# A change to a kernel

A Trainium2 kernel in raw Bass. Each change is traced through the code before it is run; then its result is given, and at the end why.

## The inputs

From the reference program:

~~~python
kernel_name = 'mk_vit_tower_d1_tok_img768_r4_5d4c5c'
~~~

The reference program's inputs, by name, type and shape:

~~~text
x: float32 [16, 3, 112, 112]
L0_tok_conv1_w: float32 [64, 3, 3, 3]
L0_tok_conv1_b: float32 [64]
L0_tok_gn1_g: float32 [64]
L0_tok_gn1_b: float32 [64]
L0_tok_rconv1_w: float32 [64, 64, 3, 3]
L0_tok_rconv1_b: float32 [64]
L0_tok_gn2_g: float32 [64]
L0_tok_gn2_b: float32 [64]
L0_tok_rconv2_w: float32 [64, 64, 3, 3]
L0_tok_rconv2_b: float32 [64]
L0_tok_proj_w: float32 [192, 64, 16, 16]
L0_tok_proj_b: float32 [192]
L0_tok_row_emb: float32 [256, 192]
L0_tok_col_emb: float32 [256, 192]
L0_attn_Wqkv: float32 [192, 576]
L0_attn_bqkv: float32 [576]
L0_attn_Wproj: float32 [192, 192]
L0_attn_bproj: float32 [192]
L0_ffn_gumbel_weights: float32 [3]
L0_ffn_n1l_g: float32 [192]
L0_ffn_n1l_b: float32 [192]
L0_ffn_n1s_g: float32 [192]
L0_ffn_n1s_b: float32 [192]
L0_ffn_w_qkv: float32 [192, 576]
L0_ffn_w_proj: float32 [192, 192]
L0_ffn_b_proj: float32 [192]
L0_ffn_n2l_g: float32 [192]
L0_ffn_n2l_b: float32 [192]
L0_ffn_n2s_g: float32 [192]
L0_ffn_n2s_b: float32 [192]
L0_ffn_w_fc1: float32 [192, 768]
L0_ffn_b_fc1: float32 [768]
L0_ffn_w_fc2: float32 [768, 192]
L0_ffn_b_fc2: float32 [192]
~~~

## The kernel

This version passes the check below. Parts that the changes do not touch are left out, as marked.

~~~python
import concourse.bass as bass
from concourse import mybir
from contextlib import ExitStack
import itertools
import numpy as np
F32, F16 = mybir.dt.float32, mybir.dt.float16
ALU, ACT = mybir.AluOpType, mybir.ActivationFunctionType
B, C, P, CH, E = 16, 3, 16, 64, 192
HP = 7
ROWS = B * HP
NPAT = ROWS * HP
SL, WD = 9, 18
PAD = SL * WD
HALF = 8 * P
U = 8
Q = 4
UNITS = NPAT // U
GU = 14
GROUPS = UNITS // GU
G = GU * U
FU = E // U
RUN = (U - 1) * PAD + 8 * WD + P
PLANE = (NPAT + 3 * U + 1) * PAD
KC = 108
WS = 64.0
EPS = 1e-5
TR, TP = 55, 64
DENSE = SL * P
NCH = 12
CHN = [11] * 8 + [10] * 4
CHS = [sum(CHN[:c]) for c in range(NCH)]
WCH = 12
LAST = (0, 8, 24, 50, 76, 102, 128)
W_READY = 14
HB = U * PAD + WD
MID = 48
STORES = 3 + 18 + 8
MEANS_AT, CONV1_AT = 10, 13
class Chain:
    def __init__(self, eng, sem, base):
        self.eng, self.sem, self.at = eng, sem, base
    def did(self, ins):
        ins.then_inc(self.sem, 1)
        self.at = self.at + 1
    def wait(self):
        self.eng.wait_ge(self.sem, self.at)
def build_front(nc, a, emb, xs, ts, wrd):
    scr = nc.dram_tensor("x_planes", (18, PLANE), F16)
    wlod = nc.dram_tensor("w_lo", (128, HALF * E), F16)
    with ExitStack() as ctx:
        def sb(name, shape, dt=F32):
            return ctx.enter_context(nc.sbuf_tensor("sb_" + name, shape, dt))
        def sem(name):
            return ctx.enter_context(nc.semaphore(name))
        WALL = (HALF + 2 * WCH) * E
        TOT = WALL + 4 * G * HALF
# ... lines 57 to 88 left out
        COL = 9 * DENSE
# ... lines 90 to 93 left out
        WR = C * P * P
# ... lines 95 to 116 left out
        rc = [[ctx.enter_context(nc.psum_tensor(f"rc{i}{q}", [128, 512], F32)) for q in range(2)] for i in range(2)]
        c1 = [ctx.enter_context(nc.psum_tensor(f"c1_{q}", [128, 512], F32)) for q in range(2)]
        pj = ctx.enter_context(nc.psum_tensor("pj", [128, 512], F32))
        st = ctx.enter_context(nc.psum_tensor("st", [128, 512], F32))
# ... lines 121 to 147 left out
        def over_groups(eng, group):
            group(0, 0, True)
            with eng.Fori(0, (GROUPS - 1) // 2) as i:
                group(2 * i + 1, 1, False)
                group(2 * i + 2, 0, False)
        def slot2(j, p, q, old):
            return (2 * GU + 2 * p + q - 3) * Q if old else j * U * 2 + (2 * p + q - 3) * Q
        def over_units(eng, g, pair, first):
            pair(g * GU, 0, first)
            with eng.Fori(1, GU // 2) as j:
                pair(g * GU + 2 * j, j, False)
# ... lines 159 to 167 left out
            def load_proj(n, p):
                sp.dma_start(stage[p], a["proj"][:, bass.ds(n * (U * DENSE), U * DENSE)]).then_inc(s_pld[p], 16)
# ... lines 170 to 176 left out
            def double_proj(n):
                p = n % 2
                sp.wait_ge(s_psh, n + 1)
                if n >= 2:
                    sp.wait_ge(s_tps, n - 1)
                for row, half in ((0, 0), (1, 1), (0, 1), (1, 0)):
                    sp.dma_start(acts[p][64 * half:64 * half + 64, row, 0:U * PAD],
                                 hfull[64 * row:64 * row + 64, :]).then_inc(s_fdup, 16)
            def store_t(n):
                p = n % 2
                sp.wait_ge(s_tev, 3 * n + 3)
                for h in range(2):
                    sp.dma_start(bass.AP(tensor=ts.tensor, offset=n * (U * TR * DENSE) + h * (Q * TR * DENSE),
                                         ap=[[DENSE, TR], [TR * DENSE, Q], [1, DENSE]]),
                                 tev[p][TP * h:TP * h + TR, :, :]).then_inc(s_ts[p], 16)
            def store_piece(m):
                if m < C:
                    if m == 0:
                        sp.wait_ge(s_xch, 42)
                    sp.dma_start(xs.rearrange("(r w) (c n) -> r c w n", w=7, c=C)[:, m], xt[:, m]).then_inc(s_scr, 16)
                else:
                    k, q = (m - C) // 6, (m - C) % 6
                    if k == 0:
                        sp.wait_ge(s_xhl, 13)
                    sp.dma_start(bass.AP(tensor=scr, offset=(6 * k + q) * PLANE, ap=[[7 * PAD, ROWS], [1, 7 * PAD]]),
                                 xhl[:, 6 * (k % 2) + q, :]).then_inc(s_scr, 16)
# ... lines 203 to 219 left out
            def load_im(u, p):
                for up in range(2):
                    sp.dma_start(im[p][54 * up:54 * up + 54, 0:RUN],
                                 bass.AP(tensor=scr, offset=u * (U * PAD) + up * WD,
                                         ap=[[1, 3], [PLANE, 18], [1, RUN]])).then_inc(s_im[p], 16)
# ... lines 225 to 232 left out
            def double(k, p, q):
                sp.wait_ge(s_sp1h, k + 1)
                for row, half in ((0, 0), (0, 1), (1, 1), (1, 0)):
                    sp.dma_start(acts[p][64 * half:64 * half + 64, row, q * Q * PAD + WD:(q + 1) * Q * PAD],
                                 hst[q][64 * row:64 * row + 64, WD:Q * PAD]).then_inc(s_dup[p][q], 16)
            def store_tokens(lo):
                sp.dma_start(emb[bass.ds(lo, 64), :], tok[0:64, :]).then_inc(s_emb, 16)
                sp.dma_start(emb[bass.ds(lo + 64, G - 64), :], tok[128 - (G - 64):128, :]).then_inc(s_emb, 16)
            def load_chunk(g, c):
                sp.wait_ge(s_pc, (g - 1) * NCH + c + 1)
                sp.dma_start(wlo[:, c % 2, 0:CHN[c], :].rearrange("p n e -> p (n e)"),
                             wlod.ap()[:, CHS[c] * E:(CHS[c] + CHN[c]) * E]).then_inc(s_wch[c % 2], 16)
# ... lines 245 to 264 left out
            def load_colour(m):
                c, half = m // 2, m % 2
                if m >= 2:
                    sp.wait_ge(s_tcd, m - 1)
                for e in range(2):
                    n = 27 * half + 9 * c
                    sp.dma_start(tc_[m % 2][e].rearrange("p t s x -> p (t s x)"),
                                 ts[e * (E // 2):(e + 1) * (E // 2), n:n + 9, :].rearrange("e t n -> e (t n)")
                                 ).then_inc(s_tc[m % 2], 16)
            def load_low(i):
                sp.dma_start(b1[:, LAST[i] * E:LAST[i + 1] * E],
                             wlod.ap()[:, LAST[i] * E:LAST[i + 1] * E]).then_inc(s_wl[i], 16)
# ... lines 277 to 334 left out
            def pair(u0, j, first):
                for p in range(2):
                    for q in range(2):
                        norm(2 * (u0 + p) + q + 3, 1 - q)
# ... lines 339 to 352 left out
            def proj_hi(i, p, wait=True):
                n = 2 * i + p
                act.wait_ge(s_pld[p], 16 * (i + 1))
                if wait:
                    act.wait_ge(s_psp, n)
                    act.wait_ge(s_fdup, 64 * n)
                nc.scalar.activation(hfull[:, :].rearrange("p (r x) -> p r x", x=WD * Q)[:, :, Q:(P + 1) * Q],
                                     stage[p].rearrange("p (r x) -> p r x", x=P * Q), ACT.Copy, scale=WS).then_inc(s_psh, 1)
# ... lines 361 to 386 left out
            def gelu1(k, q, guard=True):
                act.wait_ge(s_sh, k + 1)
                if guard:
                    act.wait_ge(s_sp1, k - 1)
                for m in range(Q):
                    ins = nc.scalar.activation(g1f[:, q * Q + m, :], c1[q][:, m * HALF:(m + 1) * HALF], ACT.Gelu,
                                               bias=gsh[q][:, m:m + 1], scale=gsc[q][:, m:m + 1])
                ins.then_inc(s_g1, 1)
            def gelu2_at(u, q, p):
                act.wait_ge(s_sh, 2 * u + q + 5)
                act.wait_ge(s_sp2, 2 * u + q + 1)
                for m in range(Q):
                    ins = nc.scalar.activation(g2f[:, q * Q + m, :], rc[p][q][:, m * HALF:(m + 1) * HALF], ACT.Gelu,
                                               bias=gsh[q][:, Q + m:Q + m + 1],
                                               scale=gsc[q][:, Q + m:Q + m + 1])
                ins.then_inc(s_g2, 1)
            def hi2(u, q, buf, slot):
                act.wait_ge(s_g2, 2 * u + q + 5)
                nc.scalar.activation(g2[buf][:, 0, bass.ds(slot, Q), :], g2f[:, q * Q:q * Q + Q, :],
                                     ACT.Copy).then_inc(s_sp2h, 1)
            def group(g, b, first):
                def pair(u0, j, first, head):
                    for p in range(2):
                        u = u0 + p
                        for q in range(2):
                            if not (first and 2 * p + q < 3):
                                if head and 2 * p + q == 3:
                                    act.wait_ge(s_pj, 1 if first else g)
                                uu, qq, pp = (u - 2, 1, p) if q == 0 else (u - 1, 0, 1 - p)
                                gelu2_at(uu, qq, pp)
                                old = head and 2 * p + q < 3
                                hi2(uu, qq, 1 - b if old else b, slot2(j, p, q, old))
                            gelu1(2 * u + 2 + q, q)
# ... lines 420 to 435 left out
            def run(gen, count=None):
                last = None
                for k, last in enumerate(gen):
                    if count is not None and k + 1 == count:
                        break
                return last
            def pairs(out, buf, q):
                def rows(k, slot, m):
                    return bass.AP(tensor=buf, offset=k * HB + (q * Q * SL + slot) * WD + m,
                                   ap=[[3 * HB, 128], [PAD, Q], [WD, 8], [1, P]])
                low = ((rwl[:, 3 * 2 + m, :], rows(2, 1, m), rwl[:, m, :], rows(2, 1, m)) for m in range(3))
                edge = ((rwl[:, 3 * 3 + m, :], rows(2, 2, m), rwl[:, 3 + m, :], rows(2, 0, m)) for m in range(3))
                odd, even = ((1, 1), (0, 1), (1, 2)), ((0, 0), (1, 1), (0, 1))
                high = ((rwd[:, 3 * ky + m, :], rows(*odd[ky], m), rwd[:, 3 * ky + m, :], rows(*even[ky], m))
                        for ky in (1, 2, 0) for m in range(3))
                for n, (w_odd, x_odd, w_even, x_even) in enumerate(itertools.chain(low, edge, high)):
                    nc.tensor.matmul(out[0:CH, :], w_odd, x_odd, start=(n == 0), stop=(n == 14))
                    yield nc.tensor.matmul(out[CH:128, :], w_even, x_even, start=(n == 0), stop=(n == 14))
            def fold_pairs(out, buf, q):
                def rows(k, t, m):
                    v = buf[:, k, q * Q * PAD:(q + 1) * Q * PAD].rearrange("p (r x) -> p r x", r=SL)
                    return v[:, t:t + 8, m * Q:(m + P) * Q]
                def wl(kind, m):
                    return fwl[:, (3 * kind + m) * CH:(3 * kind + m + 1) * CH]
                def wd(ky, m):
                    return fwd[:, (3 * ky + m) * CH:(3 * ky + m + 1) * CH]
# ... lines 462 to 495 left out
            def conv1(q, p):
                v = im[p][:, :].rearrange("p (g r w) -> p g r w", g=U, r=SL)
                nc.tensor.matmul(c1[q][0:CH, :], w1s[:, 0:CH], v[:, q * Q:q * Q + Q, 1:9, 0:P], start=True, stop=True)
                nc.tensor.matmul(c1[q][CH:128, :], w1s[:, CH:128], v[:, q * Q:q * Q + Q, 0:8, 0:P],
                                 start=True, stop=True).then_inc(s_c1, 1)
            def means(n, s):
                pe.wait_ge(s_ms, n + 1)
                pe.wait_ge(s_rd, n + 1)
                for h in range(2):
                    last = nc.tensor.matmul(st[64 * h:64 * h + 64, 0:4 * U], grp[:, 64 * h:64 * h + 64],
                                            ms[s][:, :, :, :].rearrange("p a b k -> p (a b k)"), start=True, stop=True)
                last.then_inc(s_st, 1)
# ... lines 508 to 521 left out
            def chunk_waits(g, c):
                if c == 0:
                    pe.wait_ge(s_sp2, 2 * GU * g + 2)
                    pe.wait_ge(s_pjr, g)
                pe.wait_ge(s_wch[c % 2], 16 * ((NCH // 2) * (g - 1) + c // 2 + 1))
# ... lines 527 to 562 left out
            def group0(g, b, first):
                def pair(u0, j, first):
                    for p in range(2):
                        for q in range(2):
                            emit(u0 + p, q, p, 0, 0, first, j)
                over_units(pe, 0, pair, True)
            def group(g, b, first):
                if first:
                    return group0(g, b, first)
                for j in range(GU // 2):
                    for p in range(2):
                        for q in range(2):
                            emit(g * GU + 2 * j + p, q, p, g, b, False, g * (GU // 2) + j, 4 * j + 2 * p + q)
# ... lines 576 to 602 left out
        def _(dve):
# ... lines 604 to 613 left out
            for src, dst in doubled:
                v.tensor_scalar(dst, src, WS, None, ALU.mult).then_inc(s_wprep, 1)
            for n, (src, dst) in enumerate(doubled):
                dve.wait_ge(s_wprep, 4 + n)
                v.scalar_tensor_tensor(dst[CH:128], src[CH:128], WS, dst[CH:128], ALU.mult, ALU.subtract).then_inc(s_wprep, 1)
            for src, dst in ((fl32, fwl), (tl32, twl), (lst32, low)):
                v.tensor_scalar(dst, src, WS, None, ALU.mult).then_inc(s_wprep, 1)
            v.tensor_scalar(w1hl[:, 0, :], w1st32, WS, None, ALU.mult).then_inc(s_wprep, 1)
            dve.wait_ge(s_wprep, 13)
            v.scalar_tensor_tensor(w1hl[:, 1, :], w1st32, WS, w1hl[:, 0, :], ALU.mult, ALU.subtract).then_inc(s_wprep, 1)
            def proj_split(i, p, first):
                n = 2 * i + p
                dve.wait_ge(s_psh, n + 1)
                if not first:
                    dve.wait_ge(s_tps, n - 1)
                hi = hfull[:, :].rearrange("p (r x) -> p r x", x=WD * Q)[:, :, Q:(P + 1) * Q]
                lo = acts[p][:, 2, 0:U * PAD].rearrange("p (r x) -> p r x", x=WD * Q)[:, :, Q:(P + 1) * Q]
                src = stage[p].rearrange("p (r x) -> p r x", x=P * Q)
                v.scalar_tensor_tensor(lo, src, WS, hi, ALU.mult, ALU.subtract).then_inc(s_psp, 1)
            def w_lo(i, p):
                n = 2 * i + p
                for q in range(2):
                    dve.wait_ge(s_whi, 2 * n + q + 1)
                    sl = bass.ds(n * U + q * Q, Q)
                    v.scalar_tensor_tensor(wlst[:, :, sl], rc[p][q][:, :].rearrange("p (n e) -> p n e", e=Q), 1.0 / WS,
                                           whi[:, :, sl], ALU.mult,
                                           ALU.subtract).then_inc(s_wlo, 1)
            dve.wait_ge(s_padz, 2)
            proj_split(0, 0, True)
# ... lines 643 to 647 left out
            for k in range(21):
                ins = v.bn_aggr(xmv[:, k, :], x6[:, k, :])
            ins.then_inc(s_xhl, 1)
            dve.wait_ge(s_xhl, 1)
            v.tensor_scalar(xsd[:, 0, :], xmv[:, :, 1], 256.0 / 255.0, None, ALU.mult).then_inc(s_xvar, 1)
            def fold_pair(i):
                w_lo(i, 0)
                proj_split(i + 1, 0, False)
                w_lo(i, 1)
                proj_split(i + 1, 1, False)
            fold_pair(0)
            dve.wait_ge(s_xstd, 1)
            v.tensor_scalar(xsd[:, 2, :], xsd[:, 1, :], 1e-6, float(P) ** 0.5, ALU.add, ALU.mult).then_inc(s_xvar, 1)
            dve.wait_ge(s_xvar, 2)
            v.reciprocal(xsd[:, 0, :], xsd[:, 2, :]).then_inc(s_xvar, 1)
            dve.wait_ge(s_xvar, 3)
            for k in range(21):
                t = xt[:, k // 7, k % 7, :]
                v.tensor_scalar(t, t, xmv[:, k, 0:1], xsd[:, 0, k:k + 1], ALU.subtract, ALU.mult).then_inc(s_xch, 1)
            fold_pair(1)
            dve.wait_ge(s_xch, 42)
            dve.wait_ge(s_xz, 1)
            def image_split(q):
                c, pr = q // 2, q % 2
                src = xt[:, c].rearrange("p w (r k j) -> p w r k j", k=2, j=P)[:, :, :, pr, :]
                dst = [xhl[:, 6 * h + q, :].rearrange("p (w r j) -> p w r j", w=7, r=SL)[:, :, 1:9, 1:17]
                       for h in range(2)]
                v.tensor_copy(dst[0], src).then_inc(s_xhl, 1)
                dve.wait_ge(s_xhl, 2 * q + 2)
                v.tensor_tensor(dst[1], src, dst[0], ALU.subtract).then_inc(s_xhl, 1)
            for i in range(2, 5):
                image_split(2 * i - 4)
# ... lines 680 to 687 left out
            for s in range(2):
                for k in range(1, 3):
                    v.tensor_scalar(wid[:, k, s * Q:s * Q + Q], one[:, 0:Q], 0.0, par[:, 3 * s + k:3 * s + k + 1], ALU.mult, ALU.add)
                v.memset(bn6[s][:, :, :], 0.0).then_inc(s_wid, 1)
            v.tensor_scalar(par[:, 0:1], par[:, 0:1], WS, None, ALU.mult).then_inc(s_wid, 1)
            v.tensor_scalar(par[:, 3:4], par[:, 3:4], WS, None, ALU.mult).then_inc(s_wid, 1)
            dve.wait_ge(s_wid, 4)
            for s in range(2):
                v.tensor_scalar(wid[:, 0, s * Q:s * Q + Q], one[:, 0:Q], 0.0, par[:, 3 * s:3 * s + 1], ALU.mult, ALU.add)
                for e in range(2):
                    ins = v.tensor_scalar(wid2[:, s * Q:s * Q + Q, e], one[:, 0:Q], 0.0, par[:, 3 * s:3 * s + 1], ALU.mult, ALU.add)
            ins.then_inc(s_padz, 1)
            dve.wait_ge(s_tps, FU)
            dve.wait_ge(s_padz, 3)
# ... lines 702 to 709 left out
            def channel_stats(s, src, at):
                for m in range(Q):
                    v.bn_stats(bn6[s][:, at + m, :], src[:, m * HALF:(m + 1) * HALF]).then_inc(s_dch, 1)
            def moments(n, s, n0):
                ch = Chain(dve, s_dch, n0)
                ch.wait()
                b6 = bn6[s][:, :, :].rearrange("p g (e k) -> p g e k", e=2)
                ch.did(v.tensor_tensor(ms[s][:, 0, :, :], b6[:, :, :, 1], wid2[:, :, :], ALU.add))
                ch.did(v.tensor_scalar(ms[s][:, 1, :, :], b6[:, :, :, 2], 2.0 / HALF, EPS * WS * WS, ALU.mult, ALU.add))
                dve.wait_ge(s_dch, ch.at - 1)
                ch.did(v.tensor_tensor(msq[s][:, :, :], ms[s][:, 0, :, :], ms[s][:, 0, :, :], ALU.mult))
                ch.wait()
                v.tensor_tensor(ms[s][:, 1, :, :], ms[s][:, 1, :, :], msq[s][:, :, :], ALU.add).then_inc(s_ms, 1)
            def read_means(n, s):
                dve.wait_ge(s_st, n + 1)
                v.tensor_reduce(mst[s][:, :, :], st[:, 0:4 * U].rearrange("p (a b k) -> p a b k", a=2, k=2),
                                mybir.AxisListType.X, ALU.add).then_inc(s_mv, 1)
                dve.wait_ge(s_mv, 2 * n + 1)
                v.tensor_tensor(msm[s][:, :], mst[s][:, 0, :], mst[s][:, 0, :], ALU.mult).then_inc(s_mv, 1)
                dve.wait_ge(s_mv, 2 * n + 2)
                v.tensor_tensor(mst[s][:, 1, :], mst[s][:, 1, :], msm[s][:, :], ALU.subtract).then_inc(s_rd, 1)
            def split1(k, q, p, doubled):
                dve.wait_ge(s_g1, k + 1)
                if doubled is not None:
                    dve.wait_ge(s_dup[1 - p][q], 64 * doubled)
                src = g1f[:, q * Q:q * Q + Q, :].rearrange("p g (r w) -> p g r w", w=P)
                hi = hst[q][:, :].rearrange("p (g r w) -> p g r w", g=Q, r=SL)[:, :, 1:9, 1:17]
                lo = acts[p][:, 2, q * Q * PAD:(q + 1) * Q * PAD].rearrange("p (g r w) -> p g r w", g=Q, r=SL)[:, :, 1:9, 1:17]
                v.tensor_copy(hi, src).then_inc(s_sp1h, 1)
                dve.wait_ge(s_sp1h, k + 1)
                v.tensor_tensor(lo, src, hi, ALU.subtract).then_inc(s_sp1, 1)
            def split2(k, q, buf, slot):
                dve.wait_ge(s_sp2h, k + 1)
                src = g2f[:, q * Q:q * Q + Q, :]
                hi, lo = (g2[buf][:, h, bass.ds(slot, Q), :] for h in range(2))
                v.tensor_tensor(lo, src, hi, ALU.subtract).then_inc(s_sp2, 1)
            def group(g, b, first):
                def slot(u, q, p, j, head, first):
# ... lines 748 to 761 left out
                def pair(u0, j, first, head):
                    for p in range(2):
                        for q in range(2):
                            if head and p == 1 and q == 1:
                                dve.wait_ge(s_pj, g if not first else 1)
                            slot(u0 + p, q, p, j, head, first)
                pair(g * GU, 0, first, True)
                with dve.Fori(1, GU // 2) as j:
                    pair(g * GU + 2 * j, j, False, False)
            def tokens(g):
                dve.wait_ge(s_pj, g + 2)
                dve.wait_ge(s_emb, 32 * g + 32)
                v.tensor_scalar(tok[:, :], pj[:, 0:E], 1.0 / WS, None, ALU.mult).then_inc(s_tkh, 1)
                dve.wait_ge(s_tkh, g + 1)
                v.scalar_tensor_tensor(tok[:, :], pj[:, E:2 * E], 1.0 / WS, tok[:, :], ALU.mult,
                                       ALU.add).then_inc(s_pjr, 1)
            dve.wait_ge(s_c1, 2)
            channel_stats(0, c1[0], 0)
# ... lines 780 to 798 left out
            K = 2 * UNITS
# ... lines 800 to 811 left out
            for c in range(C):
                for half in range(2):
                    dve.wait_ge(s_tc[half], 32 * (c + 1))
                    for ky in range(3):
                        for kx in range(3):
# ... lines 817 to 820 left out
                            for e in range(2):
                                T = tc_[half][e]
# ... lines 823 to 825 left out
                                v.tensor_tensor(o, o, T[:, 3 * ky + kx, off:off + 8, lo - kx + 1:hi - kx + 1],
                                                ALU.add).then_inc(s_wz, 1)
                                n += 1
                    dve.wait_ge(s_wz, n)
                    v.sem_inc(s_tcd, 1)
            dve.wait_ge(s_tb, 32)
            for e in range(2):
                ins = v.tensor_reduce(wr[e][:, WR:WR + 1], tbias[:, e, :], mybir.AxisListType.X, ALU.add)
            ins.then_inc(s_tcd, 1)
            tokens(GROUPS - 1)
NT = 8
TI = HP * HP
NH, HS = 12, 16
HID = 4 * E
HC = E // 2
HT = NH // 2
NTOK = NT * 128
LOWEST = float(np.finfo(np.float32).min)
def build_tail(nc, a, emb, xs, wrd, out):
    with ExitStack() as ctx:
        def sb(name, shape, dt=F32):
            return ctx.enter_context(nc.sbuf_tensor("tl_" + name, shape, dt))
        def sem(name):
            return ctx.enter_context(nc.semaphore("t_" + name))
        ident = sb("ident", [128, 128])
        ones = sb("ones", [1, 128])
        khalf = sb("khalf", [128, NT])
        hmask = sb("hmask", [HC, HT])
        causal = sb("causal", [128, TI])
        pos = sb("pos", [128, 2, E])
        big = sb("big", [128, 10240 + 2 * NT * E])
        wr = sb("wr", [HC, 2, C * P * P + 1])
        wrT = sb("wrT", [128, 6, E])
        brow = sb("brow", [1, 4, E])
        brow2 = sb("brow2", [1, 2, E])
        mrow = sb("mrow", [1, E])
        pjb = sb("pjb", [1, E])
# ... lines 863 to 868 left out
        st6 = sb("st6", [128, NT, 6])
        mv = sb("mv", [128, NT, 2])
        ve = sb("ve", [128, NT])
        rs = sb("rs", [128, NT])
        xT = sb("xT", [HC, 2, NTOK])
        qkT = big[0:HC, 6144:6144 + 4 * NTOK].rearrange("p (m n) -> p m n", m=4)
        vt = big[:, 10240:10240 + 2 * NT * E].rearrange("p (i j n) -> p i j n", j=HT, n=2 * HS)
        kb = [sb(f"kb{i}", [HC, 2, 2, HT, TI]) for i in range(2)]
        pr = [sb(f"pr{i}", [128, NH, 64]) for i in range(2)]
        mx = [sb(f"mx{i}", [128, NH]) for i in range(2)]
        sm = [sb(f"sm{i}", [128, NH]) for i in range(2)]
        ri = [sb(f"ri{i}", [128, NH]) for i in range(2)]
        pT = sb("pT", [128, HT, 128])
        y = sb("y", [128, E])
        yT = sb("yT", [HC + 1, 2, 128])
        wqkv = [sb(f"wqkv{i}", [HC, 2, 3 * E]) for i in range(2)]
        wpr = [sb(f"wpr{i}", [HC + 1, 2, E]) for i in range(3)]
# ... lines 886 to 888 left out
        w1 = sb("w1", [HC, 2, HID])
        b1 = sb("b1", [128, 6])
        w2 = sb("w2", [128, 6, E])
        w2v = sb("w2v", [128, 3, 6, E])
        gw = sb("gw", [128, 3])
        hid = [big[:, i * 3072:(i + 1) * 3072].rearrange("p (j n) -> p j n", j=6) for i in range(2)]
        bank = [ctx.enter_context(nc.psum_tensor(f"bank{i}", [128, 512], F32)) for i in range(8)]
        d_w, d_wb, d_tl, d_out = sem("weights"), sem("weights_of_branches"), sem("residual_weights"), sem("out")
        d_x = [sem(f"tokens{k}") for k in range(NT // 2)]
        zer = sem("zeroed")
        dch, pch = sem("dve_chain"), sem("pool_chain")
        wprep = sem("wprep")
        wrt_p, wrt_c = sem("wrT_psum"), sem("wrT_copied")
        AX = mybir.AxisListType
# ... lines 903 to 905 left out
        vz, prp = sem("values_zeroed"), sem("gated_weights")
        vbp, vbd = sem("value_bias_psum"), sem("value_bias_added")
        qk_p, qk_c, v_p, v_c = sem("qk_psum"), sem("qk_copied"), sem("v_psum"), sem("v_copied")
        kb_r, sc_p, sc_r, ex, pt_p, pt_c = (sem("kblocks"), sem("scores"), sem("scores_shifted"), sem("exp"),
                                           sem("pT_psum"), sem("pT_copied"))
        y_p, y_c, yt_p, yt_c, o_p, o_c = (sem("y_psum"), sem("y_done"), sem("yT_psum"), sem("yT_copied"),
                                          sem("o_psum"), sem("o_added"))
# ... lines 913 to 915 left out
        def _(sp):
            def ld(dst, src):
                sp.dma_start(dst, src).then_inc(done, 16)
            done = d_w
            sp.dma_start(wr[:, :, :], wrd.rearrange("(e p) n -> p e n", e=2)).then_inc(d_tl, 16)
# ... lines 921 to 925 left out
            for k in range(NT // 2):
                for i in range(2):
                    for dst, src in ((xst, xs), (embt, emb)):
                        width = src.shape[1]
                        n = 2 - (k == NT // 2 - 1 and i == 1)
                        sp.dma_start(dst[64 * i:64 * i + 64, 2 * k:2 * k + n, :],
                                     bass.AP(tensor=src.tensor, offset=(4 * k + i) * TI * width,
                                             ap=[[width, 64], [2 * TI * width, n], [1, width]])).then_inc(d_x[k], 16)
            for dst, src in ((xst, xs), (embt, emb)):
                sp.dma_start(dst[64:64 + TI, NT - 1, :], src[NPAT - TI:NPAT, :]).then_inc(d_x[NT // 2 - 1], 16)
                sp.dma_start(dst[64 + TI:128, NT - 1, :], src[0:64 - TI, :]).then_inc(d_x[NT // 2 - 1], 16)
            done = d_wb
            ld(hmask[:, :], a["hmask"])
# ... lines 939 to 951 left out
            for t in range(NT):
                sp.wait_ge(m_c, t + 1)
                for i in range(2):
                    sp.dma_start(out[2 * t + i], h[64 * i:64 * i + TI, t, :]).then_inc(d_out, 16)
            sp.wait_ge(d_out, 16 * 2 * NT)
        NW, NWB = 5, 14
        @block.gpsimd
        def _(pool):
            nc.gpsimd.memset(khalf[:, :], -0.5).then_inc(zer, 1)
            nc.gpsimd.memset(ones[:, :], 1.0).then_inc(zer, 1)
            for i in range(2):
                nc.gpsimd.memset(pr[i][:, :, :], 0.0).then_inc(zer, 1)
            pool.wait_ge(zer, 5)
            nc.gpsimd.memset(vt[:, :, :, :], 0.0).then_inc(vz, 1)
            def rstd(n, t):
                pool.wait_ge(ln_v[n], t + 1)
                nc.gpsimd.tensor_tensor(rs[:, t:t + 1], ve[:, t:t + 1], khalf[:, 0:1], ALU.pow).then_inc(ln_r[n], 1)
            def kblocks(at, t):
                n = at * NT + t
                pool.wait_ge(qk_c, 8 * at + 8)
                if n >= 2:
                    pool.wait_ge(sc_p, n - 1)
                for i in range(2):
                    for k in range(2):
                        src = qkT[:, 2 + k, t * 128 + 64 * i:t * 128 + 64 * i + TI]
                        ins = nc.gpsimd.tensor_tensor(
                            kb[n % 2][:, i, k, :, :], src.unsqueeze(1).broadcast_to((HC, HT, TI)),
                            hmask[:, :].unsqueeze(2).broadcast_to((HC, HT, TI)), ALU.mult)
                ins.then_inc(kb_r, 1)
            for t in range(NT):
                rstd(0, t)
# ... lines 983 to 993 left out
        def _(act):
            act.wait_ge(d_w, 16 * NW)
            def copy(dst, src, done, **kw):
                nc.scalar.activation(dst, src, ACT.Identity if kw else ACT.Copy, **kw).then_inc(done, 1)
            for k in range(3):
                act.wait_ge(wrt_p, k + 1)
# ... lines 1000 to 1009 left out
            def transposed(n, g=None):
                for t in range(NT):
                    act.wait_ge(ln_tp, n * NT + t + 1)
                    for k in range(2):
                        kw = {}
                        if g is not None:
                            c = g + (0 if t < NT // 2 else 2)
                            kw = dict(scale=lnp[:, k, c:c + 1], bias=lnp[:, k, c + 1:c + 2])
                        copy(xT[:, k, t * 128:(t + 1) * 128], bank[t % 4][0:HC, k * 128:(k + 1) * 128], ln_tc, **kw)
            def attention(at):
                for m in range(4):
                    for hf in range(2):
                        n = 2 * m + hf
                        act.wait_ge(qk_p, 8 * at + n + 1)
                        kw = dict(bias=qb[:, m:m + 1], scale=1.0) if at == 0 else {}
                        copy(qkT[:, m, 512 * hf:512 * hf + 512], bank[4 + n % 4][0:HC, :], qk_c, **kw)
                for i in range(NT):
                    act.wait_ge(v_p, NT * at + i + 1)
                    src = bank[i % 4][:, 0:E].rearrange("p (a j n) -> p a j n", a=2, j=HT)
                    for e in range(2):
                        copy(vt[64 * e:64 * e + 64, 2 * i:2 * i + 2, :, HS * e:HS * e + HS], src[64 * e:64 * e + 64], v_c)
                def exp(t):
                    n = at * NT + t
                    act.wait_ge(sc_r, n + 1)
                    nc.scalar.activation(pr[n % 2][:, :, 0:TI], pr[n % 2][:, :, 0:TI], ACT.Exp).then_inc(ex, 1)
                exp(0)
                exp(1)
                for t in range(NT + 1):
                    n = at * NT + t
                    if t < NT:
                        for k in range(2):
                            act.wait_ge(pt_p, 2 * n + k + 1)
                            m = (4, 2)[k]
                            copy(pT[:, 4 * k:4 * k + m, :], bank[4 + k][:, 0:m * 128].rearrange("p (a b) -> p a b", a=m), pt_c)
                    if t >= 1:
                        act.wait_ge(yt_p, n)
                        copy(yT[0:HC, :, :], bank[7][0:HC, 0:256].rearrange("p (a b) -> p a b", a=2), yt_c)
                    if t + 2 < NT:
                        exp(t + 2)
            act.wait_ge(vz, 1)
            transposed(0)
            attention(0)
            transposed(1, 0)
            attention(1)
            transposed(2, 4)
            n = 0
# ... lines 1056 to 1064 left out
        def _(pe):
# ... lines 1066 to 1080 left out
            def xt(t):
                if t % 2 == 0:
                    pe.wait_ge(d_x[t // 2], 64 + 64 * (t == NT - 2))
                for k in range(2):
                    if t >= 2:
                        pe.wait_ge(xt_c, 2 * (t - 2) + k + 1)
                    for j in range((4, 2)[k]):
                        m = 4 * k + j
                        last = nc.tensor.transpose(bank[2 * (t % 2) + k][:, j * 128:(j + 1) * 128],
                                                   xst[:, t, m * 128:(m + 1) * 128], ident[:, :])
                    last.then_inc(xt_p, 1)
# ... lines 1092 to 1103 left out
            def transposed(n, m):
                for t in range(NT):
                    pe.wait_ge(ln_x[m], t + 1)
                    if t >= 4:
                        pe.wait_ge(ln_tc, 2 * (n * NT + t - 4) + 2)
                    for k in range(2):
                        last = nc.tensor.transpose(bank[t % 4][0:HC, k * 128:(k + 1) * 128],
                                                   xn[:, t, k * HC:(k + 1) * HC], ident[:, :])
                    last.then_inc(ln_tp, 1)
            def attention(at, n_tc):
                w = wqkv[at]
                pe.wait_ge(ln_tc, n_tc)
                for m in range(4):
                    for hf in range(2):
                        n = 2 * m + hf
                        if n >= 4:
                            pe.wait_ge(qk_c, 8 * at + n - 3)
                        for k in range(2):
                            last = mm(bank[4 + n % 4][0:HC, :], w[:, k, m * HC:(m + 1) * HC],
                                      xT[:, k, 512 * hf:512 * hf + 512], start=(k == 0), stop=(k == 1))
                        last.then_inc(qk_p, 1)
                for i in range(NT):
                    if i >= 4:
                        pe.wait_ge(v_c, 2 * (NT * at + i - 3))
                    for m in range(2):
                        for k in range(2):
                            for e in range(2):
                                last = mm(bank[i % 4][64 * e:64 * e + 64, m * HC:(m + 1) * HC],
                                          xT[:, k, i * 128 + 64 * m:i * 128 + 64 * m + 64],
                                          w[:, k, 2 * E + e * HC:2 * E + (e + 1) * HC], start=(k == 0), stop=(k == 1))
                    last.then_inc(v_p, 1)
                def scores(t):
                    n = at * NT + t
                    pe.wait_ge(kb_r, n + 1)
                    if n >= 2:
                        pe.wait_ge(sc_r, n - 1)
                    for k in range(2):
                        for i in range(2):
                            last = mm(bank[2 * (n % 2) + k][64 * i:64 * i + 64, 0:HT * TI],
                                      qkT[:, k, t * 128 + 64 * i:t * 128 + 64 * i + 64],
                                      kb[n % 2][:, i, k, :, :].rearrange("p a b -> p (a b)"), start=True, stop=True)
                    last.then_inc(sc_p, 1)
                pe.wait_ge(qk_c, 8 * at + 8)
                pe.wait_ge(v_c, 2 * NT * (at + 1))
                scores(0)
                scores(1)
                for t in range(NT + 1):
                    n = at * NT + t
                    if t < NT:
                        pe.wait_ge(ex, n + 1)
                        for j in range(HT):
                            last = nc.tensor.transpose(bank[4 + j // 4][:, (j % 4) * 128:(j % 4 + 1) * 128],
                                                       pr[n % 2][:, 2 * j:2 * j + 2, :].rearrange("p a b -> p (a b)"),
# ... lines 1157 to 1159 left out
                    if t >= 1:
                        pe.wait_ge(y_c, n)
                        if n >= 2:
                            pe.wait_ge(o_c, n - 1)
# ... lines 1164 to 1168 left out
                        scores(t + 2)
                    if t < NT:
                        for j in range(HT):
                            if j % 4 == 0:
                                pe.wait_ge(pt_c, 2 * n + j // 4 + 1)
                            for i in range(2):
                                last = mm(bank[6][64 * i:64 * i + 64, j * 2 * HS:(j + 1) * 2 * HS],
                                          pT[:, j, 64 * i:64 * i + 64], vt[:, 2 * t + i, j, :], start=True, stop=True)
                        last.then_inc(y_p, 1)
                    if t >= 1:
                        pe.wait_ge(yt_c, n)
                        small = at == 1 and t - 1 >= NT // 2
                        wp = wpr[at + small]
# ... lines 1182 to 1200 left out
            def hidden(v):
                for j in range(6):
                    n = 6 * v + j
                    if n >= 4:
                        pe.wait_ge(h_c, n - 3)
                    ks = [(k, min(HC, keep[v] - HC * k)) for k in range(2) if keep[v] > HC * k]
                    for x, (k, c) in enumerate(ks):
                        last = mm(bank[n % 4][:, :], w1[0:c, k, j * 128:(j + 1) * 128],
                                  xT[0:c, k, 512 * (v > 0):512 * (v > 0) + 512], start=(x == 0), stop=(x == len(ks) - 1))
                    last.then_inc(h_p, 1)
# ... lines 1211 to 1230 left out
        def _(dve):
            v = nc.vector
            count = [0]
            def link(ins):
                count[0] += 1
                ins.then_inc(dch, 1)
                dve.wait_ge(dch, count[0])
            def variance(n, t, x):
                link(v.bn_stats(st6[:, t, :], x[:, t, :]))
                link(v.bn_aggr(mv[:, t, :], st6[:, t, :]))
                v.tensor_scalar(ve[:, t:t + 1], mv[:, t, 1:2], EPS, None, ALU.add).then_inc(ln_v[n], 1)
            def normed(n, t, x, dst):
                dve.wait_ge(ln_r[n], t + 1)
                v.tensor_scalar(dst[:, t, :], x[:, t, :], mv[:, t, 0:1], rs[:, t:t + 1], ALU.subtract,
                                ALU.mult).then_inc(ln_x[n], 1)
            v.memset(yT[HC:HC + 1, :, :], 1.0).then_inc(zer, 1)
            dve.wait_ge(d_w, 16 * NW)
            dve.wait_ge(wrt_p, 4)
            v.tensor_tensor(brow[:, 0, :], bank[3][0:1, 0:E], pjb[:, :], ALU.add).then_inc(wprep, 1)
            def token(t):
                dve.wait_ge(tk_p, t + 1)
                v.tensor_tensor(h[:, t, :], bank[4 + t % 4][:, 0:E], embt[:, t, :], ALU.add).then_inc(tk_c, 1)
                dve.wait_ge(tk_c, t + 1)
                variance(0, t, h)
                if t >= 1:
                    normed(0, t - 1, h, xn)
# ... lines 1257 to 1266 left out
            dve.wait_ge(vbp, 1)
            v.tensor_tensor(wpr[0][HC:HC + 1, 0, :], brow[:, 1, :], bank[7][0:1, 0:E], ALU.add).then_inc(vbd, 1)
            for i in range(3):
                v.tensor_scalar(w2v[:, i, :, :], w2[:, :, :], gw[:, i:i + 1], None, ALU.mult)
# ... lines 1271 to 1280 left out
            def attention(at, x):
                def soft(t):
                    n = at * NT + t
                    dve.wait_ge(sc_p, n + 1)
                    if n >= 2:
                        dve.wait_ge(pt_p, 2 * (n - 1))
                    p, m = pr[n % 2], mx[n % 2]
                    src = [bank[2 * (n % 2) + k][:, 0:HT * TI].rearrange("p (a b) -> p a b", a=HT) for k in range(2)]
                    heads = [slice(HT * k, HT * k + HT) for k in range(2)]
                    if at == 0:
                        for k in range(2):
                            ins = v.tensor_tensor(p[:, heads[k], 0:TI], src[k],
                                                  causal[:, :].unsqueeze(1).broadcast_to((128, HT, TI)), ALU.add)
                        link(ins)
                        src = [p[:, heads[k], 0:TI] for k in range(2)]
                    for k in range(2):
                        ins = v.tensor_reduce(m[:, heads[k]], src[k], AX.X, ALU.max)
                    link(ins)
                    for k in range(2):
                        ins = v.tensor_tensor(p[:, heads[k], 0:TI], src[k],
                                              m[:, heads[k]].unsqueeze(2).broadcast_to((128, HT, TI)), ALU.subtract)
                    ins.then_inc(sc_r, 1)
                soft(0)
                soft(1)
                for t in range(NT + 1):
                    n = at * NT + t
                    if t < NT:
                        dve.wait_ge(ex, n + 1)
                        link(v.tensor_reduce(sm[n % 2][:, :], pr[n % 2][:, :, 0:TI], AX.X, ALU.add))
                        v.reciprocal(ri[n % 2][:, :], sm[n % 2][:, :]).then_inc(dch, 1)
                        count[0] += 1
                    if t + 2 < NT:
                        soft(t + 2)
                    if t < NT:
                        dve.wait_ge(y_p, n + 1)
                        dve.wait_ge(dch, count[0])
                        v.tensor_tensor(y[:, :].rearrange("p (a b) -> p a b", a=NH),
                                        bank[6][:, 0:E].rearrange("p (a b) -> p a b", a=NH),
                                        ri[n % 2][:, :].unsqueeze(2).broadcast_to((128, NH, HS)), ALU.mult).then_inc(y_c, 1)
                    if t >= 1:
                        dve.wait_ge(o_p, n)
                        v.tensor_tensor(x[:, t - 1, :], x[:, t - 1, :], bank[7][:, 256:256 + E], ALU.add).then_inc(o_c, 1)
                        dve.wait_ge(o_c, n)
                        norms(at, t - 1)
            def norms(at, t):
# ... lines 1326 to 1347 left out
            for half in range(2):
                for t in range(4):
                    dve.wait_ge(m_p, t + 1 if half == 0 else 12 + t + 1)
                    n = 4 * half + t
                    v.tensor_tensor(h[:, n, :], h[:, n, :], bank[4 + t][:, 0:E], ALU.add).then_inc(m_c, 1)
def build_program(nc, a, out):
    emb = nc.dram_tensor("scratch_emb", (NPAT, E), F32).ap()
    xs = nc.dram_tensor("scratch_x", (NPAT, C * P * P), F32).ap()
    ts = nc.dram_tensor("scratch_fold", (E, TR, SL * P), F32).ap()
    wrd = nc.dram_tensor("scratch_residual", (E, C * P * P + 1), F32).ap()
    build_front(nc, a, emb, xs, ts, wrd)
    build_tail(nc, a, emb, xs, wrd, out)
def layout(inp):
# ... lines 1361 to 1406 left out
    at = []
# ... lines 1408 to 1429 left out
    o["gw"] = np.tile(f["gumbel_weights"], (128, 1))
    o["brow"] = np.stack([inp["L0_attn_bproj"], f["b_proj"]])[None]
    return o
def kernel(**inputs):
# ... lines 1434 to 1439 left out
    for name, v in arr.items():
        v = _np.ascontiguousarray(v)
        arrays[f"in_{name}"] = v
        a[name] = nc.dram_tensor(f"in_{name}", v.shape, mybir.dt.from_np(v.dtype), kind="ExternalInput").ap()
    out = nc.dram_tensor("out_tokens", (B, TI, E), F32, kind="ExternalOutput").ap()
# ... lines 1445 to 1448 left out
~~~

## The check

Each version is built for the chip and then run in the instruction-level simulator with its race detector on. The run must end, and the outputs must be finite and agree with the reference within bounds. A version can fail by a data race, a semaphore race, a deadlock, NaN or inf, wrong values, a read of memory that it has not written, or a refusal by the build. The simulator fills memory that was never written with NaN and refuses most reads of bytes that still belong to an earlier tile.

## Change 1, to the kernel above

~~~diff
--- before.py
+++ after.py
@@ -853,7 +853,8 @@
         hmask = sb("hmask", [HC, HT])
         causal = sb("causal", [128, TI])
         pos = sb("pos", [128, 2, E])
-        big = sb("big", [128, 10240 + 2 * NT * E])
+        VW = 2 * HS + 2
+        big = sb("big", [128, 10240 + 2 * NT * HT * VW])
         wr = sb("wr", [HC, 2, C * P * P + 1])
         wrT = sb("wrT", [128, 6, E])
         brow = sb("brow", [1, 4, E])
@@ -872,11 +873,10 @@
         rs = sb("rs", [128, NT])
         xT = sb("xT", [HC, 2, NTOK])
         qkT = big[0:HC, 6144:6144 + 4 * NTOK].rearrange("p (m n) -> p m n", m=4)
-        vt = big[:, 10240:10240 + 2 * NT * E].rearrange("p (i j n) -> p i j n", j=HT, n=2 * HS)
+        vt = big[:, 10240:10240 + 2 * NT * HT * VW].rearrange("p (i j n) -> p i j n", j=HT, n=VW)
         kb = [sb(f"kb{i}", [HC, 2, 2, HT, TI]) for i in range(2)]
         pr = [sb(f"pr{i}", [128, NH, 64]) for i in range(2)]
         mx = [sb(f"mx{i}", [128, NH]) for i in range(2)]
-        sm = [sb(f"sm{i}", [128, NH]) for i in range(2)]
         ri = [sb(f"ri{i}", [128, NH]) for i in range(2)]
         pT = sb("pT", [128, HT, 128])
         y = sb("y", [128, E])
@@ -892,7 +892,8 @@
         w2v = sb("w2v", [128, 3, 6, E])
         gw = sb("gw", [128, 3])
         hid = [big[:, i * 3072:(i + 1) * 3072].rearrange("p (j n) -> p j n", j=6) for i in range(2)]
-        bank = [ctx.enter_context(nc.psum_tensor(f"bank{i}", [128, 512], F32)) for i in range(8)]
+        two = [ctx.enter_context(nc.psum_tensor(f"bank{i}", [128, 1024], F32)) for i in range(4)]
+        bank = [two[i // 2][:, 512 * (i % 2):512 * (i % 2) + 512] for i in range(8)]
         d_w, d_wb, d_tl, d_out = sem("weights"), sem("weights_of_branches"), sem("residual_weights"), sem("out")
         d_x = [sem(f"tokens{k}") for k in range(NT // 2)]
         zer = sem("zeroed")
@@ -963,6 +964,10 @@
                 nc.gpsimd.memset(pr[i][:, :, :], 0.0).then_inc(zer, 1)
             pool.wait_ge(zer, 5)
             nc.gpsimd.memset(vt[:, :, :, :], 0.0).then_inc(vz, 1)
+            for e in range(2):
+                pool.wait_ge(vz, e + 1)
+                nc.gpsimd.memset(vt[64 * e:64 * e + 64, :, :, 2 * HS + e:2 * HS + e + 1], 1.0).then_inc(vz, 1)
+            pool.wait_ge(vz, 3)
             def rstd(n, t):
                 pool.wait_ge(ln_v[n], t + 1)
                 nc.gpsimd.tensor_tensor(rs[:, t:t + 1], ve[:, t:t + 1], khalf[:, 0:1], ALU.pow).then_inc(ln_r[n], 1)
@@ -1023,17 +1028,22 @@
                         act.wait_ge(qk_p, 8 * at + n + 1)
                         kw = dict(bias=qb[:, m:m + 1], scale=1.0) if at == 0 else {}
                         copy(qkT[:, m, 512 * hf:512 * hf + 512], bank[4 + n % 4][0:HC, :], qk_c, **kw)
-                for i in range(NT):
+                def value(i):
                     act.wait_ge(v_p, NT * at + i + 1)
-                    src = bank[i % 4][:, 0:E].rearrange("p (a j n) -> p a j n", a=2, j=HT)
+                    src = bank[4 + i % 4][:, 0:E].rearrange("p (a j n) -> p a j n", a=2, j=HT)
                     for e in range(2):
                         copy(vt[64 * e:64 * e + 64, 2 * i:2 * i + 2, :, HS * e:HS * e + HS], src[64 * e:64 * e + 64], v_c)
                 def exp(t):
                     n = at * NT + t
                     act.wait_ge(sc_r, n + 1)
                     nc.scalar.activation(pr[n % 2][:, :, 0:TI], pr[n % 2][:, :, 0:TI], ACT.Exp).then_inc(ex, 1)
+                for i in range(5):
+                    value(i)
                 exp(0)
+                value(5)
                 exp(1)
+                value(6)
+                value(7)
                 for t in range(NT + 1):
                     n = at * NT + t
                     if t < NT:
@@ -1046,7 +1056,7 @@
                         copy(yT[0:HC, :, :], bank[7][0:HC, 0:256].rearrange("p (a b) -> p a b", a=2), yt_c)
                     if t + 2 < NT:
                         exp(t + 2)
-            act.wait_ge(vz, 1)
+            act.wait_ge(vz, 3)
             transposed(0)
             attention(0)
             transposed(1, 0)
@@ -1122,13 +1132,15 @@
                             last = mm(bank[4 + n % 4][0:HC, :], w[:, k, m * HC:(m + 1) * HC],
                                       xT[:, k, 512 * hf:512 * hf + 512], start=(k == 0), stop=(k == 1))
                         last.then_inc(qk_p, 1)
-                for i in range(NT):
-                    if i >= 4:
+                def value(i):
+                    if i < 4:
+                        pe.wait_ge(qk_c, 8 * at + 5 + i)
+                    else:
                         pe.wait_ge(v_c, 2 * (NT * at + i - 3))
                     for m in range(2):
                         for k in range(2):
                             for e in range(2):
-                                last = mm(bank[i % 4][64 * e:64 * e + 64, m * HC:(m + 1) * HC],
+                                last = mm(bank[4 + i % 4][64 * e:64 * e + 64, m * HC:(m + 1) * HC],
                                           xT[:, k, i * 128 + 64 * m:i * 128 + 64 * m + 64],
                                           w[:, k, 2 * E + e * HC:2 * E + (e + 1) * HC], start=(k == 0), stop=(k == 1))
                     last.then_inc(v_p, 1)
@@ -1143,10 +1155,14 @@
                                       qkT[:, k, t * 128 + 64 * i:t * 128 + 64 * i + 64],
                                       kb[n % 2][:, i, k, :, :].rearrange("p a b -> p (a b)"), start=True, stop=True)
                     last.then_inc(sc_p, 1)
+                for i in range(4):
+                    value(i)
                 pe.wait_ge(qk_c, 8 * at + 8)
-                pe.wait_ge(v_c, 2 * NT * (at + 1))
                 scores(0)
                 scores(1)
+                for i in range(4, NT):
+                    value(i)
+                pe.wait_ge(v_c, 2 * NT * (at + 1))
                 for t in range(NT + 1):
                     n = at * NT + t
                     if t < NT:
@@ -1172,7 +1188,7 @@
                             if j % 4 == 0:
                                 pe.wait_ge(pt_c, 2 * n + j // 4 + 1)
                             for i in range(2):
-                                last = mm(bank[6][64 * i:64 * i + 64, j * 2 * HS:(j + 1) * 2 * HS],
+                                last = mm(bank[6][64 * i:64 * i + 64, j * VW:(j + 1) * VW],
                                           pT[:, j, 64 * i:64 * i + 64], vt[:, 2 * t + i, j, :], start=True, stop=True)
                         last.then_inc(y_p, 1)
                     if t >= 1:
@@ -1285,38 +1301,30 @@
                     if n >= 2:
                         dve.wait_ge(pt_p, 2 * (n - 1))
                     p, m = pr[n % 2], mx[n % 2]
-                    src = [bank[2 * (n % 2) + k][:, 0:HT * TI].rearrange("p (a b) -> p a b", a=HT) for k in range(2)]
-                    heads = [slice(HT * k, HT * k + HT) for k in range(2)]
+                    src = two[n % 2][:, :].rearrange("p (k n) -> p k n", k=2)[:, :, 0:HT * TI]
+                    src = src.rearrange("p k (a b) -> p k a b", a=HT)
+                    dst = p[:, :, :].rearrange("p (k a) b -> p k a b", k=2)[:, :, :, 0:TI]
+                    m = m[:, :].rearrange("p (k a) -> p k a", k=2)
                     if at == 0:
-                        for k in range(2):
-                            ins = v.tensor_tensor(p[:, heads[k], 0:TI], src[k],
-                                                  causal[:, :].unsqueeze(1).broadcast_to((128, HT, TI)), ALU.add)
-                        link(ins)
-                        src = [p[:, heads[k], 0:TI] for k in range(2)]
-                    for k in range(2):
-                        ins = v.tensor_reduce(m[:, heads[k]], src[k], AX.X, ALU.max)
-                    link(ins)
-                    for k in range(2):
-                        ins = v.tensor_tensor(p[:, heads[k], 0:TI], src[k],
-                                              m[:, heads[k]].unsqueeze(2).broadcast_to((128, HT, TI)), ALU.subtract)
-                    ins.then_inc(sc_r, 1)
+                        link(v.tensor_tensor(dst, src, causal[:, :].unsqueeze(1).unsqueeze(1).broadcast_to((128, 2, HT, TI)),
+                                             ALU.add))
+                        src = dst
+                    link(v.tensor_reduce(m, src, AX.X, ALU.max))
+                    v.tensor_tensor(dst, src, m.unsqueeze(3).broadcast_to((128, 2, HT, TI)), ALU.subtract).then_inc(sc_r, 1)
                 soft(0)
                 soft(1)
                 for t in range(NT + 1):
                     n = at * NT + t
-                    if t < NT:
-                        dve.wait_ge(ex, n + 1)
-                        link(v.tensor_reduce(sm[n % 2][:, :], pr[n % 2][:, :, 0:TI], AX.X, ALU.add))
-                        v.reciprocal(ri[n % 2][:, :], sm[n % 2][:, :]).then_inc(dch, 1)
-                        count[0] += 1
                     if t + 2 < NT:
                         soft(t + 2)
                     if t < NT:
                         dve.wait_ge(y_p, n + 1)
-                        dve.wait_ge(dch, count[0])
-                        v.tensor_tensor(y[:, :].rearrange("p (a b) -> p a b", a=NH),
-                                        bank[6][:, 0:E].rearrange("p (a b) -> p a b", a=NH),
-                                        ri[n % 2][:, :].unsqueeze(2).broadcast_to((128, NH, HS)), ALU.mult).then_inc(y_c, 1)
+                        o = bank[6][:, 0:HT * VW].rearrange("p (j n) -> p j n", j=HT)
+                        r = ri[n % 2][:, :].rearrange("p (j e) -> p j e", j=HT)
+                        link(v.reciprocal(r, o[:, :, 2 * HS:VW]))
+                        v.tensor_tensor(y[:, :].rearrange("p (j e n) -> p j e n", j=HT, e=2),
+                                        o[:, :, 0:2 * HS].rearrange("p j (e n) -> p j e n", e=2),
+                                        r.unsqueeze(3).broadcast_to((128, HT, 2, HS)), ALU.mult).then_inc(y_c, 1)
                     if t >= 1:
                         dve.wait_ge(o_p, n)
                         v.tensor_tensor(x[:, t - 1, :], x[:, t - 1, :], bank[7][:, 256:256 + E], ALU.add).then_inc(o_c, 1)
~~~

### Trace

1. The hunks, in order.
- `VW = 34`. `big` grows from 10240+3072 to 10240+3264 words, and `vt` becomes `[128, 16, 6, 34]`. `sm` is removed.
- Eight one-bank PSUM tensors become four `[128, 1024]` tensors `two`, with `bank[i]` a 512-column view.
- Pool: two memsets of 1.0 into `vt` columns 32 and 33, with `vz` reaching 3.
- ACT: value copies read `bank[4 + i % 4]` and are interleaved with `exp(0)` and `exp(1)`. The wait on `vz` becomes 3.
- PE: values go to banks 4-7, four before `scores(0)` and `scores(1)` and four after. The full `v_c` wait moves after them.
- PE: the product into bank 6 has stride 34.
- DVE: `soft` uses one instruction over two banks. The sum and its `ex` wait go away, and the reciprocal reads bank 6.

2. Space and views. `big` gains 192 words, 768 bytes per partition, and `sm` gives back 96. The growth is small, and the total cannot be formed because some allocations are left out. `hid` ends at 6144, `qkT` runs 6144 to 10240, and `vt` runs 10240 to 13504, exactly the new end. Any views of `big` in the left-out lines are not judged.

3. PSUM geometry. Four tensors of 4 KiB make 16 KiB, the whole partition. `bank[5]` is `two[2][:, 512:1024]`, exactly one 2 KiB bank, so every printed matmul output stays within one bank. The widest use, `bank[...][0:HC, :]`, is 512 columns. The Trainium skill (Advanced Engine Details) states that a single instruction may read several PSUM banks on this chip, which covers the DVE read of `two[n % 2]`. Only one input of each DVE op is in PSUM: `causal` and `m` are in SBUF.

4. Operand shapes in `soft`. `src` is [128, 2, 6, 49] with strides 512, 49, 1. `dst` has strides 384, 64, 1. `causal` after two `unsqueeze(1)` has strides 0, 0, 1, and `m.unsqueeze(3)` has 6, 1, 0. Is three free dimensions too many for `tensor_tensor`? The Vector scalar-operands page of the Trainium skill names this layout as three 3-D patterns. If that count included the partition dimension, three free dimensions would not fit. `split1` runs `v.tensor_tensor(lo, src, hi, ...)` with g, r, w where `lo` cannot merge (strides 162, 18, 1), so three free dimensions are encodable. `tensor_reduce` takes the same input and writes (k, a), with X the innermost 49. Head 6k+a lands where `heads[k]` put it before.

5. Pool memsets. The zero fill gives `vz` = 1. For e=0 `pool.wait_ge(vz, 1)` passes and column 32 of partitions 0-63 becomes 1.0, giving `vz` = 2. For e=1 the wait is 2, column 33 of partitions 64-127 is set, and `vz` = 3. The overlapping writes are therefore ordered across the Q7 cores. ACT waits for 3 before `transposed(0)`, and its copies write only `HS * e:HS * e + HS`, columns 0-31. The ones survive both attentions. PE reads `vt` after `pe.wait_ge(v_c, 2 * NT * (at + 1))`, whose increments come from ACT after its `vz` wait, so the memsets are ordered before the reads too.

6. Denominator values. `pT[:, j, ...]` holds head 2j on partitions 0-63 and head 2j+1 on 64-127. Column 32 of the product is the sum for head 2j, and column 33 for head 2j+1. Do the 15 padding keys add to it? `pr` is zeroed in full once, and both the shift and the exp write `0:TI` only, so the padding contributes 0. `r` views `ri` as (j e), thus head 2j+e, and `y` as (j e n), matching value columns 16e+n. The maximum entry of each row gives exp(0)=1, so the reciprocal is finite.

7. PE values 0-3. Bank 4+i was last filled by qk piece n=4+i and copied by ACT as increment 5+i. The line `pe.wait_ge(qk_c, 8 * at + 5 + i)` demands 5, 6, 7, 8 for at=0 and 13 to 16 for at=1. That is exact, with no collision while ACT reads the next bank.

8. PE values 4-7. i=4 waits `v_c` 2, i=5 waits 4, i=6 waits 6, i=7 waits 8. For at=1 they are 18, 20, 22, 24. Each is both copies of value i-4, the previous occupant of that bank. ACT reads `bank[4 + i % 4]` after `v_p`, so writer and reader name the same bank. Within a value, m=0 finishes its k pair before m=1 issues `start=True` in the same quadrants, so clearing the bits harms no open group.

9. Banks 0-3 for scores. The transposes used banks 0-3, and `pe.wait_ge(ln_tc, n_tc)` precedes the attention; its actual number is passed in left-out lines. For at=1 `scores(0)` has n=8 and waits `sc_r` 7. The old guard for value readers in these banks is no longer needed, because values moved to banks 4-7.

10. Possible cycle. ACT: values 0-4, `exp(0)`, value 5, `exp(1)`, values 6, 7. ACT blocks at value 4 until `v_p` 5, which PE sends after `scores(0)` and `scores(1)`. Those need `kb_r`, which needs `qk_c` 8, already sent by ACT. Value 4 needs only `v_c` 2. `exp(0)` needs DVE `soft(0)`, which needs `sc_p` 1. Meanwhile PE can issue all of values 4-7, since value 7 needs only the copies of value 3. `exp(1)` needs `soft(1)`, which needs `sc_p` 2. At the end `v_c` reaches 16 and PE enters the loop. For at=1 `soft` at n=8 needs `pt_p` 14, reached in at=0. No cycle appears.

11. The transposes of t=0 write banks 4 and 5 and the y product bank 6, after all value copies, by the moved `v_c` wait. Bank 7 is also past value 7.

12. Removed `dve.wait_ge(ex, n + 1)`. Could `soft(t + 2)` overwrite `pr[n % 2]` before exp or the transposes are done? At t=0 it waits `pt_p` 2, at t=3 (n'=5) `pt_p` 8, and at t=5 (n'=7) 12. The argument `2 * (n - 1)` with n'=n+2 is both transpose groups of n, and PE issued those after `ex` n+1. The increment lines are left out, but the ACT copies wait for the same 2n+k+1 count. The last trip t=8 does neither `soft` nor y.

13. DVE loop. At t=0 `soft(2)` needs `sc_p` 3; PE sends it after the transposes of 0 and before the y product of 0, without `y_c` at t=0. At t=1 PE waits `y_c` 1, which DVE gives in its t=0 trip after `soft(2)`. At t=1 `soft(3)` needs `pt_p` 4, sent before PE's `y_c` wait, and `sc_p` 4 after it. The order fits. No `count` increment remains without its instruction.

14. Bank 6 and `ri`. The reciprocal follows `y_p` n+1, reads columns 34j+32 and 34j+33, and `link` waits for it before the multiply reads `ri`, so the same-engine read after write is fenced. PE rewrites bank 6 only after `y_c`, which is on the multiply. 6 × 34 = 204 columns fit. Both halves 64i are written, so all 128 rows read are initialised. The matmuls are single `start=True` products, so clearing bits loses nothing.

15. `mx` reuse for at=1: the reduce writes `m` first. Its `pt_p` wait reaches back through `ex` and `sc_r` to the subtract that read `m`. `xT` is still read by values 4-7, but the next ACT overwrite waits for `ln_tp` from later PE transposes, which complete in order.

16. No fault is found. The riskiest access is the two-bank, three-free-dimension PSUM read in `soft`, closed by the single-instruction multi-bank rule and by the form of `split1`. The next is the moved value banks, closed by `qk_c, 8 * at + 5 + i`. Residual risk is in the left-out lines that use `bank` or `big`. The forecast is a pass.

Verdict before the run: it passes the check (chance of passing: 87 in 100).

### Result

The version passed the check. It also gave the right result on a Trainium2 chip.

## Why change 1 passed

A near version failed with a data race:

~~~text
RaceCondition: Serialization hazard (Pool instruction with Q7 core 0 writing SBUF partitions 64-79 then Pool instruction with Q7 core 4 writing SBUF partitions 64-79): the earlier instruction is Pool instruction #1021 and engine Pool is only synchronized with Pool instructions through #1020 when the current instruction issues; two Q7 cores both reading, or both writing, the same 16 SBUF partitions at the same time can corrupt data and hang the Pool engine (seen on trn2 hardware). Make the Pool engine wait for the earlier instruction's completion before it issues the current one.
Earlier instruction:
[cut]
~~~

From that version to this one:

~~~diff
--- before.py
+++ after.py
@@ -968,4 +968,5 @@
                 pool.wait_ge(vz, e + 1)
                 nc.gpsimd.memset(vt[64 * e:64 * e + 64, :, :, 2 * HS + e:2 * HS + e + 1], 1.0).then_inc(vz, 1)
+            pool.wait_ge(vz, 3)
             def rstd(n, t):
                 pool.wait_ge(ln_v[n], t + 1)
~~~

The easiest place to break is the end of the new Pool block. The e=1 memset covers `vt[64:128]`. Since Q7 cores are counted from the operand's start partition, core 0 writes partitions 64-79. The next printed Pool instruction is the `tensor_tensor` in `rstd(0, 0)`. Its output `rs[:, t:t + 1]` starts at partition 0, so core 4 takes partitions 64-79. `rstd` waits only for `ln_v[n]`, which DVE raises in `variance`; in the printed lines that says nothing about the memset.

`pool.wait_ge(vz, 3)` supplies the missing completion: 1 from the zero fill plus 2 from the loop. Inside the loop, `pool.wait_ge(vz, e + 1)` already separates the full memset from each half.

The near version differs only by that line. Its message names "Q7 core 0 writing SBUF partitions 64-79 then" core 4 on the same partitions, with Pool synchronized only through #1020 while #1021 is pending. The likely pair is the e=1 memset and the first `rstd`; the cut message does not print it. The bytes differ, but the message's rule is about two cores on the same 16 partitions. Before the change, the full `vt` memset and `rstd` both started at partition 0, giving each core the same partitions.

The trace in hindsight. The forecast was right, but the trace reached the deciding place only partly. Step 5 ordered the three memsets and the later ACT and PE uses. It did not name `pool.wait_ge(vz, 3)` or examine the `rstd` behind the last memset, and step 16 ranked the `soft` read as riskiest instead.

The recounted figures hold: `vt` ends at 13504, `vz` reaches 3, values 0-3 wait for `qk_c` 5 to 8 and then 13 to 16, and the product uses 204 columns.

The pass settles, for this build and run, the legality of the two-bank `soft` operands and the absence of a deadlock in the new value order. Steps 9, 12 and 13 leaned partly on left-out lines: the `n_tc` argument, the `pt_p` increments and the condition around `scores(t + 2)`.

To carry over. When a Pool instruction is added whose operand starts at a partition other than 0, recount its cores from that start. Check that Pool waits for its completion before the next Pool instruction that puts a different core on the same 16 partitions, both reading or both writing, even where the bytes differ.
